# A change to a kernel

A Trainium2 kernel in raw Bass. Each change is traced through the code before it is run; then its result is given, and at the end why.

## The inputs

From the reference program:

~~~python
kernel_name = 'mk_gnn_preln_d4_gnn_r32_6e41b1'
~~~

The reference program's inputs, by name, type and shape:

~~~text
x: float32 [3125, 64]
src: int32 [103125]
dst: int32 [103125]
edge_attr_64: float32 [103125, 64]
edge_weight: float32 [103125]
edge_weight_n2: float32 [103125]
L0_gnn_W: float32 [64, 64]
L0_gnn_b: float32 [64]
L0_gnn_eps: float32 []
L1_gnn_W: float32 [64, 64]
L1_gnn_b: float32 [64]
L2_gnn_W: float32 [64, 64]
L2_gnn_b: float32 [64]
L2_gnn_deg_coeff: float32 [2]
L2_gnn_coeff_param: float32 [3]
L2_gnn_scale_param: float32 [1]
L3_gnn_W1: float32 [64, 128]
L3_gnn_b1: float32 [128]
L3_gnn_W2: float32 [128, 64]
L3_gnn_b2: float32 [64]
L3_gnn_bn_gamma: float32 [64]
L3_gnn_bn_beta: float32 [64]
~~~

## The kernel

This version passes the check below. Parts that the changes do not touch are left out, as marked.

~~~python
import numpy as np
import concourse.bass as bass
from concourse import mybir
from contextlib import ExitStack
N = 3125
E = 103125
D = 64
P = 128
HID = 128
NB = -(-N // P)
NP_ = NB * P
GROUP = 8 * P
SPAN = 64
NG = -(-E // GROUP)
NT = -(-E // P)
TPP = 7
WIN = 8
A = 8
BW = -(-N // A)
NPAIR = -(-N // (WIN * 4 * 2))
NWIN = NPAIR * 8
ROWS = A * BW
ROW_BUFS = 4
NQUAD = 2 * NPAIR // ROW_BUFS
NOWHERE = 8191
BATCH = 3
NTP = NT + BATCH + (NT + BATCH) % 2
CHANNELS = 3
LN_EPS = 1e-5
BN_EPS = 1e-5
COS_EPS = 1e-8
UNIT = 256.0
RING = 5
MOST = 2048
def gnn(nc, x_in, src_g, dst_g, src_t, dst_t, dst_n, ew_t, ew2_t, edge_attr,
        w0T, b0, eps0, w1T, b1, w2, b2, deg_coeff, coeff_param, scale_param,
        w3a, b3a, w3b, b3b, bn_gamma, bn_beta, out):
    f32, bf16, f16, i32 = mybir.dt.float32, mybir.dt.bfloat16, mybir.dt.float16, mybir.dt.int32
    ALU, ACT, AX = mybir.AluOpType, mybir.ActivationFunctionType, mybir.AxisListType
    ds = bass.ds
    ctx = ExitStack()
    with ctx:
        def sb(name, shape, dt=f32):
            return ctx.enter_context(nc.sbuf_tensor(name, shape, dt))
        def pb(name, shape):
            return ctx.enter_context(nc.psum_tensor(name, shape, f32))
        def sem(name):
            return ctx.enter_context(nc.semaphore(name))
        table = [nc.dram_tensor(f"node_table{n}", [NP_, D], f32) for n in range(3)]
        base_T = nc.dram_tensor("base_T", [NP_, ROWS], f32)
        count = nc.dram_tensor("count", [NP_, NP_], f16)
        tile_lo_d = nc.dram_tensor("tile_lo_d", [TPP * P], f32)
        tile_hi_d = nc.dram_tensor("tile_hi_d", [TPP * P], f32)
        ranges_d = nc.dram_tensor("ranges_d", [NG, 10], i32)
        deg_d = nc.dram_tensor("deg_d", [NP_], f32)
        inv_norm_d = nc.dram_tensor("inv_norm_d", [NP_], f32)
# ... lines 57 to 65 left out
        iota_node = sb("iota_node", [P, NP_])
        iota_bw = sb("iota_bw", [P, BW], f16)
        ident = sb("ident", [P, P])
        row_of = sb("row_of", [P, 1])
        row_of_i = sb("row_of_i", [P, 1], i32)
        ranges = sb("ranges", [1, NG * 10], i32)
        tile_lo = sb("tile_lo", [P, TPP])
# ... lines 73 to 81 left out
        xc = sb("xc", [P, NB, D])
# ... lines 83 to 86 left out
        deg_rows = sb("deg_rows", [NB, P])
        inv_row = sb("inv_row", [NB, P])
        idx = sb("idx", [P, ROW_BUFS, 8], i32)
        rows_in = sb("rows_in", [P, ROW_BUFS, 8 * D])
        msg_ea = sb("msg_ea", [P, 2, 8, 2 * D])
        onehot = sb("onehot", [P, 2, 8 * SPAN])
        in_window = sb("in_window", [P, 4, BATCH, WIN], f16)
        window_lhs = sb("window_lhs", [P, 4, BATCH, CHANNELS * A * WIN], f16)
        window_rhs = sb("window_rhs", [P, 4, BATCH, BW + 1], f16)
        stage = sb("stage", [P, 4, BW])
        deg_parts = sb("deg_parts", [D, NWIN])
        deg_sel = sb("deg_sel", [D, WIN])
        deg_out = sb("deg_out", [NWIN // 4, 4, WIN])
        w0 = sb("w0", [D, D])
        w1 = sb("w1", [P, D])
# ... lines 102 to 110 left out
        b_bc = sb("b_bc", [P, 3, D])
        b3a_c = sb("b3a_c", [HID, 1])
        col64 = sb("col64", [D, 8])
        coef = sb("coef", [P, 24])
        zero_h = sb("zero_h", [P, P], f16)
        zeros = sb("zeros", [P, BW + 1])
        arena = sb("arena", [P, max(NP_ + 4 * RING * BW, NTP * CHANNELS * A // 2, (RING + 3) * NP_ // 2)])
        def prep(n, dt=f32):
            v = arena[:, n * TPP * P:(n + 1) * TPP * P]
            return v if dt == f32 else v.bitcast(dt)
        edge_values = arena[:, 0:NTP * CHANNELS * A // 2].bitcast(f16).rearrange("p (c a t) -> p c a t", c=CHANNELS, a=A)
        acc_flat = acc[:, :]
        x_flat, h_flat, xc_flat = (t[:, :, :].rearrange("p b d -> p (b d)") for t in (x, h, xc))
        inv_bc = arena[:, 0:NP_]
        rings = arena[:, NP_:NP_ + 4 * RING * BW].rearrange("p (r s w) -> p r s w", r=4, s=RING)
        base_in, pos_t, clamp_t, neg_t = (rings[:, r] for r in range(4))
        count_tiles = arena[:, 0:RING * NP_ // 2].bitcast(f16).rearrange("p (s n) -> p s n", s=RING)
        sums = arena[:, RING * NP_ // 2:RING * NP_ // 2 + NP_]
        h_parts = arena[:, RING * NP_ // 2 + NP_:RING * NP_ // 2 + 3 * NP_ // 2].bitcast(f16).rearrange("p (b c) -> p b c", b=NB)
        unit = arena[:, 0:NP_].rearrange("p (b c) -> p b c", b=NB)
        hT = hT_all[0:D, :]
        unit_hi = hT_all[:, 0:NP_ // 2].bitcast(f16)
# ... lines 133 to 139 left out
        misc_flat = misc[:, :, :].rearrange("p a b -> p (a b)")
        cos_ps = [win_ps[:, 0, 0:BW], win_ps[:, 1, 0:BW], agg_ps[:, 0, 0:BW], agg_ps[:, 1, 0:BW], misc[:, 3, 0:BW]]
        prop_ps = misc[0:D, 2, 0:BW]
        sum_ps = [win_ps[:, 0, :], win_ps[:, 1, :], agg_ps[:, 0, :], agg_ps[:, 1, :], misc[:, 0, :], misc[:, 1, :],
                  misc[:, 2, 0:NP_ - 6 * 512]]
        names = ("dst_nat_in edges_in tiles_in coef_in weights_in nodes_in bounds_st bounds_ld ranges_st ranges_ld "
# ... lines 146 to 153 left out
                 "pool_ranges most_ready most_mm one_ready one_mm h_scaled "
                 "x_ready out_st dve_seq act_seq gp_seq count_pad many_ok many_mm gather_ok acc_cleared "
                 "short_ok short_mm clamp_ok unit_ready unit_done "
                 "parts_seq parts_ready count_used sum_done sums_ready").split()
        s = {n: sem(n) for n in names}
        row_in = [sem(f"row_in{i}") for i in range(ROW_BUFS)]
        gather_in = [sem(f"gather_in{i}") for i in range(2)]
        group_done = [sem(f"group_done{i}") for i in range(2)]
        attr_in = [sem(f"attr_in{i}") for i in range(ROW_BUFS)]
        ea_in = [sem(f"ea_in{i}") for i in range(2)]
        stage_st = [sem(f"stage_st{i}") for i in range(4)]
        count_ld = [sem(f"count_ld{i}") for i in range(RING)]
        base_ld = [sem(f"base_ld{i}") for i in range(RING)]
        block = ctx.enter_context(nc.Block())
        HALF = [NG - NG // 2, NG // 2]
        TR_GROUPS = -(-NB // 4)
        def bc(ap, axis, n):
            shape = list(ap.shape)
            shape.insert(axis, n)
            return ap.unsqueeze(axis).to_broadcast(shape)
        def masked(eng, value, mask):
            low = nc.s_assert_within(value & mask, 0, mask, skip_runtime_bounds_check_because="it is masked")
            return eng.snap(low)
        def load_ranges(eng, regs, it):
            eng.reg_load(regs, ranges[0:1, ds(it * 10, 10)])
            most = (N - 1, N) + 4 * (NT - 1, NT)
            return [eng.snap(r, min_val=0, max_val=m) for r, m in zip(regs, most)]
        def window_ranges(engine, k, link):
            lo_bc, hi_bc = prep(6)[0:NG, 0:NT], prep(7)[0:NG, 0:NT]
            lo_cand, end_cand = window_slots(k)
            row = window_row[:, 2 * k:2 * k + 2]
            link(engine.tensor_scalar(row[:, 0:1], row_of[:, :], 4.0 * WIN, float(k * WIN), ALU.mult, ALU.add))
            link(engine.tensor_scalar(row[:, 1:2], row[:, 0:1], WIN - 1.0, None, ALU.add))
            link(engine.tensor_scalar(lo_cand, lo_bc, row[0:NG, 1:2], None, ALU.is_le))
            link(engine.tensor_scalar(end_cand, hi_bc, row[0:NG, 0:1], None, ALU.is_ge))
            link(engine.tensor_tensor(lo_cand, lo_cand, end_cand, ALU.mult))
            link(engine.tensor_tensor(end_cand, lo_cand, iota_node[0:NG, 1:NT + 1], ALU.mult))
            link(engine.tensor_scalar(lo_cand, lo_cand, -4096.0, None, ALU.mult))
            link(engine.tensor_tensor(lo_cand, lo_cand, iota_node[0:NG, 0:NT], ALU.add))
        def window_slots(k):
            return (prep(n)[0:NG, 0:NT] for n in ((8, 9), (8, 9), (10, 11), (12, 13))[k])
        def load_clamped(eng):
            eng.wait_ge(s["clamp_ok"], 1)
            return eng.value_load(short_i[0:1, 0:1], min_val=0, max_val=P * NB * NB)
        def load_choice(eng):
            eng.wait_ge(s["gather_ok"], 1)
            return eng.value_load(gather_i[0:1, 0:1], min_val=0, max_val=NB * P * P)
        @block.sync
        def _(sp):
# ... lines 203 to 206 left out
            for n, (a, dt) in enumerate(((dst_t, i32), (src_t, i32), (dst_g, i32), (ew_t, f32), (ew2_t, f32))):
                sp.dma_start(prep(1 + n, dt)[:, 0:a.shape[1]], a).then_inc(s["tiles_in"], 16)
            sp.dma_start(src_group[:, :], src_g).then_inc(s["edges_in"], 16)
            for n, a in enumerate((deg_coeff, coeff_param, scale_param, eps0)):
                at = (0, 2, 5, 6)[n]
                sp.dma_start(coef[:, at:at + a.shape[1]], a.partition_broadcast(P)).then_inc(s["coef_in"], 16)
            sp.wait_ge(s["bounds_ok"], 1)
            for d, t in ((tile_lo_d, tile_lo), (tile_hi_d, tile_hi)):
# ... lines 215 to 219 left out
            def store_table(n):
                sp.wait_ge(s["h_ready"], n + 1)
                sp.dma_start(table[(0, 1, None, 2)[n]][:, :].rearrange("(b p) d -> p b d", p=P), h[:, :, :]).then_inc(s["table_st"], 16)
            def edges_of(it):
                first = min(it * GROUP, E - GROUP) if isinstance(it, int) else it * GROUP
                return edge_attr[ds(first, GROUP), :]
            def load_addend(it, m, quad):
                if not (isinstance(it, int) and it < ROW_BUFS):
                    sp.wait_ge(s["msg_ready"], it - ROW_BUFS + 1)
                sp.dma_start(rows_in[:, m, :], edges_of(it).rearrange("(p t) d -> p (t d)", p=P)).then_inc(attr_in[m], 16)
            def load_ea(it, half, use):
                sp.wait_ge(group_done[half], use + 1)
                sp.dma_start(msg_ea[:, half, :, D:2 * D], edges_of(it).rearrange("(p t) d -> p t d", p=P)).then_inc(ea_in[half], 16)
# ... lines 233 to 257 left out
            def store_windows(it, first, end):
                for k in range(first, end):
                    sp.wait_ge(s["staged"], it * 4 + k + 3)
                    sp.dma_start(base_T[ds(it * 32 + k * WIN, WIN), :].rearrange("d (a b) -> a d b", a=A),
                                 stage[D:P, k, :]).then_inc(stage_st[k], 16)
                    sp.dma_start(count[ds(it * 32 + k * WIN, WIN), 0:ROWS].rearrange("d (a b) -> a d b", a=A),
                                 stage_count[:, k, :]).then_inc(stage_st[k], 16)
            def feed_group(it, m, quad):
                if not isinstance(it, int) or it + ROW_BUFS < NG:
                    load_addend(it + ROW_BUFS, m, quad + 1)
                store_windows(it, 0, 1)
                load_ea(it + 2, m % 2, quad * 2 + m // 2 + 1)
                store_windows(it, 1, 4)
# ... lines 271 to 277 left out
            sp.wait_ge(s["deg_copied"], 1)
            sp.dma_start(deg_d[0:NWIN * WIN].rearrange("(j w d) -> w j d", j=4, d=WIN), deg_out[:, :, :]).then_inc(s["deg_st"], 16)
            sp.wait_ge(s["deg_st"], 32)
            sp.dma_start(deg_rows[:, :], deg_d[:].rearrange("(b p) -> b p", p=P)).then_inc(s["deg_ld"], 16)
            gather = load_choice(sp)
            def source_sums(layer, n):
                with sp.If(gather > 0):
                    store_table(n)
                with sp.Else():
                    with sp.Fori(0, NB // RING) as i:
                        for k in range(RING):
                            sp.wait_ge(s["count_used"], i * RING + layer * NB + k + 1)
                            sp.dma_start_transpose(count_tiles[:, k, :], count[:, ds(i * (RING * P) + k * P, P)]).then_inc(count_ld[k], 16)
                    sp.sem_inc(s["table_st"], 16)
            for k in range(4):
                sp.wait_ge(stage_st[k], 32 * (2 * NPAIR + 1))
            sp.wait_ge(s["count_pad"], 16)
            source_sums(0, 1)
            clamped = load_clamped(sp)
            with sp.If(clamped > 0):
                sp.wait_ge(s["inv_copied"], 1)
# ... lines 299 to 301 left out
            with sp.Fori(0, A) as a:
                for k in range(NB):
                    sp.wait_ge(s["gain_ready"], a * NB + k + 1)
                    sp.dma_start(base_in[:, k % RING, :], base_T[k * P:(k + 1) * P, ds(a * BW, BW)]).then_inc(base_ld[k % RING], 16)
            sp.wait_ge(s["prop_done"], A * NB + RING)
            source_sums(1, 3)
            sp.wait_ge(s["x_ready"], 1)
            sp.dma_start(out[0:(NB - 1) * P, :].rearrange("(b p) d -> p b d", p=P), x[:, 0:NB - 1, :]).then_inc(s["out_st"], 16)
            sp.dma_start(out[(NB - 1) * P:N, :], x[0:N - (NB - 1) * P, NB - 1, :]).then_inc(s["out_st"], 16)
            sp.wait_ge(s["out_st"], 32)
        @block.gpsimd
        def _(gp):
            acc_i = acc_flat.bitcast(i32)
            nc.gpsimd.iota(row_of_i[:, :], [[0, 1]], base=0, channel_multiplier=1).then_inc(s["iota_made"], 1)
            nc.gpsimd.iota(acc_i[:, 0:NP_], [[1, NP_]], base=0, channel_multiplier=0).then_inc(s["iota_made"], 1)
            gp.sem_inc(s["tb_ready"], RING)
            steps = [0]
            def link(ins):
                steps[0] += 1
                ins.then_inc(s["gp_seq"], 1)
                gp.wait_ge(s["gp_seq"], steps[0])
# ... lines 323 to 330 left out
            def gather_group(p, it, buf, signal, **add):
                nc.gpsimd.tensor_copy(idx[:, buf, :], src_group[:, ds(it * 8, 8)]).then_inc(s["idx_ready"], 1)
                gp.wait_ge(s["idx_ready"], p * NG + it + 1 if isinstance(it, int) else gp.snap(groups, min_val=0) + 1)
                gp.reg_add(groups, groups, 1)
                for j in range(8):
                    nc.gpsimd.indirect_dma_start(
                        rows_in[:, buf, j * D:(j + 1) * D], None, table[p][:, :],
                        bass.IndirectOffsetOnAxis(ap=idx[:, buf, j:j + 1], axis=0), **add).then_inc(signal[buf], 16)
            def add_group(it, m, quad):
                gp.wait_ge(attr_in[m], quad * 16 + 16)
                gather_group(0, it, m, row_in, compute_op=ALU.add)
            def gather_pass(p):
                def one(it, half, use):
                    gp.wait_ge(group_done[half], HALF[half] * p + 1 + use)
                    gather_group(p, it, half, gather_in)
                gp.wait_ge(s["table_st"], 16 * (p + 1))
                with gp.Fori(0, NG // 2) as i:
                    one(i * 2, 0, i)
                    one(i * 2 + 1, 1, i)
                one(NG - 1, 0, NG // 2)
# ... lines 351 to 370 left out
        def _(act):
            done = [0]
            def link(ins):
                done[0] += 1
                ins.then_inc(s["act_seq"], 1)
                act.wait_ge(s["act_seq"], done[0])
            act.sem_inc(s["staged"], 2)
            def std(n):
                act.wait_ge(s["var_ready"], n + 1)
                nc.scalar.activation(stat[:, 2, :], stat[:, 1, :], ACT.Sqrt).then_inc(s["std_ready"], 1)
# ... lines 381 to 387 left out
            def take_transposed(n):
                for q in range(TR_GROUPS):
                    w = min(4, NB - 4 * q) * P
                    act.wait_ge(s["tr_ready"], n * TR_GROUPS + q + 1)
                    nc.scalar.copy(hT[:, q * 512:q * 512 + w], misc[0:D, q % 3, 0:w]).then_inc(s["tr_taken"], 1)
            take_transposed(0)
            def relu_group(m, quad):
                act.wait_ge(row_in[m], quad * P + P)
                act.wait_ge(group_done[m % 2], quad * 2 + m // 2 + 1)
                nc.scalar.activation(msg_ea[:, m % 2, :, 0:D], rows_in[:, m, :].rearrange("p (t d) -> p t d", d=D),
                                     ACT.Relu).then_inc(s["msg_ready"], 1)
            def take_windows(it, first, end):
                for k in range(first, end):
                    act.wait_ge(s["win_done"], it * 4 + k + 1)
                    nc.scalar.copy(deg_parts[:, ds(it * 4 + k, 1)], win_ps[0:D, k % 2, BW:BW + 1])
                    act.wait_ge(stage_st[k], it * 32 + 32)
                    nc.scalar.copy(stage_count[:, k, :], win_ps[0:D, k % 2, 0:BW])
                    nc.scalar.copy(stage[D:P, k, :], win_ps[D:P, k % 2, 0:BW]).then_inc(s["staged"], 1)
            def finish_group(it, m, quad):
                take_windows(it, 0, 1)
                relu_group((m + 1) % ROW_BUFS, quad + (m + 1) // ROW_BUFS)
                take_windows(it, 1, 4)
# ... lines 410 to 417 left out
            act.wait_ge(s["deg_mm"], 1)
            nc.scalar.copy(deg_out[:, :, :].rearrange("w j d -> w (j d)"), win_ps[0:NWIN // 4, 0, 0:4 * WIN]).then_inc(s["deg_copied"], 1)
            gather = load_choice(act)
            def take_sums(layer):
                with act.If(gather > 0):
                    pass
                with act.Else():
                    for j in range(0, 7, 2):
                        act.wait_ge(s["sum_done"], layer * 7 + j + 1)
                        w = sum_ps[j].shape[-1]
                        nc.scalar.copy(sums[:, j * 512:j * 512 + w], sum_ps[j]).then_inc(s["sums_ready"], 1)
            std(1)
            take_transposed(1)
            take_sums(0)
            std(2)
            take_transposed(2)
# ... lines 434 to 436 left out
            with act.If(clamped > 0):
# ... lines 438 to 440 left out
                with act.Fori(0, A) as a:
                    for k in range(NB):
# ... lines 443 to 445 left out
                        nc.scalar.activation(pos_t[:, k % RING, :], cos_ps[k % RING], ACT.Relu, scale=coef[:, 12:13])
                        nc.scalar.activation(neg_t[:, k % RING, :], cos_ps[k % RING], ACT.Relu, scale=coef[:, 13:14]).then_inc(s["pn_ready"], 1)
                    act.wait_ge(s["prop_done"], a * NB + NB + RING)
                    nc.scalar.copy(acc_flat[0:D, ds(a * BW, BW)], prop_ps).then_inc(s["prop_taken"], 1)
# ... lines 450 to 475 left out
        def _(dve):
            done = [0]
            def link(ins):
                done[0] += 1
                ins.then_inc(s["dve_seq"], 1)
                dve.wait_ge(s["dve_seq"], done[0])
# ... lines 482 to 492 left out
            v.tensor_copy(iota_bw[:, :], iota_node[:, 0:BW])
            v.memset(agg_ps[:, :, :], 0.0)
            link(v.tensor_scalar(ident[:, :], iota_node[:, 0:P], row_of[:, :], None, ALU.is_equal))
            v.memset(acc_flat, 0.0)
            v.tensor_reduce(deg_sel[:, :], ident[0:D, 0:D].rearrange("p (a d) -> p d a", d=WIN), AX.X, ALU.add).then_inc(s["ident_ok"], 1)
            dve.wait_ge(s["dst_nat_in"], 16)
            nat = prep(0, i32).rearrange("p (t e) -> p t e", t=TPP)
            v.tensor_reduce(tile_lo[:, :], nat, AX.X, ALU.min)
            v.tensor_reduce(tile_hi[:, :], nat, AX.X, ALU.max).then_inc(s["bounds_ok"], 1)
            def layernorm_relu(n):
                link(v.tensor_reduce(stat[:, 0, :], x[:, :, :], AX.X, ALU.add))
                link(v.tensor_scalar(stat[:, 0, :], stat[:, 0, :], 1.0 / D, None, ALU.mult))
                link(v.tensor_tensor(xc[:, :, :], x[:, :, :], bc(stat[:, 0, :], 2, D), ALU.subtract))
                link(v.tensor_tensor(h_flat, xc_flat, xc_flat, ALU.mult))
                link(v.tensor_reduce(stat[:, 1, :], h[:, :, :], AX.X, ALU.add))
                v.tensor_scalar(stat[:, 1, :], stat[:, 1, :], 1.0 / D, LN_EPS, ALU.mult, ALU.add).then_inc(s["var_ready"], 1)
                dve.wait_ge(s["std_ready"], n + 1)
                link(v.reciprocal(stat[:, 3, :], stat[:, 2, :]))
                v.scalar_tensor_tensor(h[:, :, :], xc[:, :, :], 0.0, bc(stat[:, 3, :], 2, D), ALU.max, ALU.mult).then_inc(s["h_ready"], 1)
                dve.wait_ge(s["h_ready"], n + 1)
            dve.wait_ge(s["nodes_in"], 32)
            layernorm_relu(0)
# ... lines 515 to 560 left out
            def take_ranges(k):
                lo, end = ends_f[:, 2 + 2 * k:3 + 2 * k], ends_f[:, 3 + 2 * k:4 + 2 * k]
                lo_cand, end_cand = window_slots(k)
                v.tensor_reduce(end, end_cand, AX.X, ALU.max)
                link(v.tensor_reduce(lo, lo_cand, AX.X, ALU.min))
                link(v.tensor_scalar(lo_cand[:, 0:1], lo, 0.0, 4096.0, ALU.is_lt, ALU.mult))
                link(v.tensor_tensor(lo, lo, lo_cand[:, 0:1], ALU.add))
                link(v.tensor_scalar(lo, lo, float(NT - 1), None, ALU.min))
                link(v.tensor_scalar(lo_cand[:, 0:1], lo, 1.0, None, ALU.add))
                link(v.tensor_tensor(end, end, lo_cand[:, 0:1], ALU.max))
# ... lines 571 to 610 left out
            def take_agg(n, rows, signal):
                total = acc_flat[0:rows, ds(dve.snap(prev, min_val=0, max_val=NP_), SPAN)]
                buf = masked(dve, (n + 1), 1)
                dve.wait_ge(s["agg_done"], n + 1)
                dve.wait_ge(s["agg_taken"], n + 1)
                v.tensor_tensor(total, total, agg_ps[0:rows, ds(buf, 1), 0:SPAN].rearrange("p o m -> p (o m)"), ALU.add).then_inc(signal, 1)
            def onehots(it, first, end, rows):
                with dve.Fori(first, end, SPAN) as b:
                    n = dve.snap(aggs, min_val=0)
                    buf = masked(dve, n, 1)
                    v.tensor_tensor(onehot[:, ds(buf, 1), :].rearrange("p o (t n) -> p (o t) n", t=8),
                                    bc(iota_node[:, ds(b, SPAN)], 1, 8),
                                    bc(dst_group[:, ds(it * 8, 8)], 2, SPAN), ALU.is_equal).then_inc(s["oh_ready"], 1)
                    take_agg(n, rows, s["agg_taken"])
                    dve.reg_mov(prev, b)
                    dve.reg_add(aggs, aggs, 1)
# ... lines 627 to 640 left out
            def group(p, it, windows):
                r = load_ranges(dve, regs, it)
                onehots(it, r[0], r[1], P if p == 0 else D)
                for k in range(4 if windows else 0):
                    window_visits(it, k, r[2 + 2 * k], r[3 + 2 * k])
            def edge_pass(p):
                rows = P if p == 0 else D
                dve.reg_mov(prev, NP_)
                n_pairs = NPAIR if p == 0 else NG // 2
                with dve.Fori(0, n_pairs) as i:
                    group(p, i * 2, p == 0)
                    group(p, i * 2 + 1, p == 0)
                for it in range(2 * n_pairs, NG):
                    group(p, it, False)
                take_agg(dve.snap(aggs, min_val=0), rows, s["pass_done"])
                dve.wait_ge(s["pass_done"], p + 1)
            edge_pass(0)
            dve.wait_ge(s["tr_taken"], TR_GROUPS)
            v.scalar_tensor_tensor(hT[:, :], hT[:, :], coef[0:D, 15:16], acc_flat[0:D, 0:NP_], ALU.mult, ALU.add).then_inc(s["z_ready"], 1)
            dve.wait_ge(s["deg_ld"], 16)
            link(v.tensor_scalar(many[:, :], deg_rows[:, :], float(MOST), None, ALU.is_gt))
            v.tensor_reduce(many_blocks[:, :], many[:, :], AX.X, ALU.add).then_inc(s["many_ok"], 1)
            dve.wait_ge(s["mm_ready"], 1)
            node_ps = misc_flat[:, 0:NB * D].rearrange("p (b d) -> p b d", d=D)
            link(v.tensor_tensor(xc[:, :, :], node_ps, bc(b_bc[:, 0, :], 1, NB), ALU.add))
            dve.wait_ge(s["many_mm"], 1)
            v.tensor_copy(gather_i[:, :], win_ps[0:1, 1, P:P + 1]).then_inc(s["gather_ok"], 1)
            v.tensor_scalar(w1[D:P, :], w1[D:P, :], 1.0 / MOST, None, ALU.mult)
            v.tensor_scalar(w3[D:P, :], w3[D:P, :], 1.0 / MOST, None, ALU.mult)
            link(v.tensor_scalar(rdeg[:, :], win_ps[:, 1, 0:NB], 1.0, None, ALU.add))
            v.reciprocal(rdeg[:, :], rdeg[:, :])
            link(v.scalar_tensor_tensor(x_flat, xc_flat, 0.0, x_flat, ALU.max, ALU.add))
            dve.wait_ge(s["table_st"], 16)
            layernorm_relu(1)
            gather = load_choice(dve)
            def source_sums(layer):
                with dve.If(gather > 0):
                    v.memset(acc_flat[0:D, :], 0.0).then_inc(s["acc_cleared"], 1)
                    dve.wait_ge(s["acc_cleared"], layer + 1)
                    edge_pass(layer + 1)
                    v.memset(sums[D:P, :], 0.0)
                    v.tensor_copy(sums[0:D, :], acc_flat[0:D, 0:NP_]).then_inc(s["sums_ready"], 7)
                with dve.Else():
                    v.tensor_copy(h_parts[:, :, 0:D], h[:, :, :]).then_inc(s["parts_seq"], 1)
                    dve.wait_ge(s["parts_seq"], 2 * layer + 1)
                    v.tensor_tensor(xc[:, :, :], h[:, :, :], h_parts[:, :, 0:D], ALU.subtract).then_inc(s["parts_seq"], 1)
                    dve.wait_ge(s["parts_seq"], 2 * layer + 2)
                    v.tensor_scalar(h_parts[:, :, D:P], xc[:, :, :], float(MOST), None, ALU.mult).then_inc(s["parts_ready"], 1)
                    for j in range(1, 7, 2):
                        dve.wait_ge(s["sum_done"], layer * 7 + j + 1)
                        v.tensor_copy(sums[:, j * 512:(j + 1) * 512], sum_ps[j]).then_inc(s["sums_ready"], 1)
            source_sums(0)
            dve.wait_ge(s["mm_ready"], 2)
            link(v.tensor_tensor(xc[:, :, :], node_ps, bc(rdeg[:, :], 2, D), ALU.mult))
            link(v.tensor_tensor(xc[:, :, :], xc[:, :, :], bc(b_bc[:, 1, :], 1, NB), ALU.add))
            link(v.tensor_tensor(x_flat, x_flat, xc_flat, ALU.add))
            dve.wait_ge(s["table_st"], 32)
            layernorm_relu(2)
            dve.wait_ge(s["mm_ready"], 3)
            v.tensor_tensor(h[:, :, :], node_ps, bc(b_bc[:, 2, :], 1, NB), ALU.add).then_inc(s["wh_ready"], 1)
            dve.wait_ge(s["wh_ready"], 1)
            link(v.tensor_tensor(xc_flat, h_flat, h_flat, ALU.mult))
            v.tensor_reduce(stat[:, 0, :], xc[:, :, :], AX.X, ALU.add).then_inc(s["norm2_ready"], 1)
            dve.wait_ge(s["norm_ready"], 1)
            link(v.tensor_scalar(stat[:, 1, :], stat[:, 1, :], 1e-30, None, ALU.max))
# ... lines 706 to 710 left out
            def clamp(a, k):
                dve.wait_ge(s["tb_ready"], a * NB + k + 1)
                v.tensor_scalar(clamp_t[:, k % RING, :], inv_bc[:, ds(a * BW, BW)], stat[:, 2, k:k + 1], 1.0 / COS_EPS,
                                ALU.mult, ALU.min).then_inc(s["clamp_ready"], 1)
            def combine(a, k):
                dve.wait_ge(s["pn_ready"], a * NB + k + 1)
                pos = pos_t[:, k % RING, :]
                v.tensor_tensor(pos, pos, neg_t[:, k % RING, :], ALU.subtract).then_inc(s["sub_done"], 1)
                dve.wait_ge(s["tb_ready"], a * NB + k + 1 + RING)
                dve.wait_ge(s["sub_done"], a * NB + k + 1)
                v.tensor_tensor(pos, pos, base_in[:, k % RING, :], ALU.mult).then_inc(s["gain_ready"], 1)
            def weigh(a, k):
                dve.wait_ge(s["pn_ready"], a * NB + k + 1)
                pos = pos_t[:, k % RING, :]
                v.scalar_tensor_tensor(pos, cos_ps[k % RING], coef[:, 17:18], pos, ALU.mult, ALU.add).then_inc(s["sub_done"], 1)
            def gain(a, k):
                dve.wait_ge(base_ld[k % RING], (a * (NB // RING) + k // RING + 1) * 16)
                dve.wait_ge(s["sub_done"], a * NB + k + 1)
                pos = pos_t[:, k % RING, :]
                v.tensor_tensor(pos, pos, base_in[:, k % RING, :], ALU.mult).then_inc(s["gain_ready"], 1)
# ... lines 731 to 774 left out
            dve.wait_ge(s["bn_tr"], 1)
            v.tensor_tensor(x[:, :, :], x[:, :, :], node_ps, ALU.add).then_inc(s["x_ready"], 1)
        @block.tensor
        def _(pe):
# ... lines 779 to 785 left out
            pe.wait_ge(s["most_ready"], 1)
            nc.tensor.transpose(misc[0:1, 3, 0:P], base_most[:, 0:1], ident[:, :]).then_inc(s["most_mm"], 1)
            pe.wait_ge(s["one_ready"], 1)
            mm(misc[:, 3, P:P + 1], lhsT=ones_row[:, :], rhs=base_most[0:1, 1:2], start=True, stop=True).then_inc(s["one_mm"], 1)
            pe.wait_ge(s["weights_in"], 16 * 15)
            pe.sem_inc(s["count_used"], RING)
            pe.wait_ge(s["ranges_ld"], 16)
            def transpose_nodes(n):
                for q in range(TR_GROUPS):
                    if n * TR_GROUPS + q >= 3:
                        pe.wait_ge(s["tr_taken"], n * TR_GROUPS + max(q - 2, 0))
                    for b in range(4 * q, min(4 * q + 4, NB)):
                        last = nc.tensor.transpose(misc[0:D, q % 3, (b % 4) * P:(b % 4 + 1) * P], h[:, b, :], ident[:, :])
                    last.then_inc(s["tr_ready"], 1)
            def node_product(w):
                for b in range(NB):
                    last = mm(misc_flat[:, b * D:(b + 1) * D], lhsT=hT[:, b * P:(b + 1) * P], rhs=w[:, :], start=True, stop=True)
                last.then_inc(s["mm_ready"], 1)
            regs = [pe.alloc_register(f"pe_range{n}") for n in range(10)]
            visit = pe.alloc_register("pe_visit")
# ... lines 806 to 846 left out
            def edge_pass(p):
                n_pairs = NPAIR if p == 0 else NG // 2
                with pe.Fori(0, n_pairs) as i:
                    group(p, i * 2, 0, i, p == 0)
                    group(p, i * 2 + 1, 1, i, p == 0)
                for it in range(2 * n_pairs, NG):
                    group(p, it, it % 2, it // 2, False)
            pe.wait_ge(s["h_ready"], 1)
            transpose_nodes(0)
            edge_pass(0)
            pe.wait_ge(s["staged"], 2 + NWIN)
            for j in range(4):
                w = NWIN // 4
                last = mm(win_ps[0:w, 0, j * WIN:(j + 1) * WIN], lhsT=deg_parts[:, j * w:(j + 1) * w], rhs=deg_sel[:, :], start=True, stop=True)
            last.then_inc(s["deg_mm"], 1)
            pe.wait_ge(s["z_ready"], 1)
            node_product(w0)
            pe.wait_ge(s["many_ok"], 1)
            nc.tensor.transpose(win_ps[:, 1, 0:NB], deg_rows[:, :], ident[0:NB, 0:NB])
            mm(win_ps[0:1, 1, P:P + 1], lhsT=many_blocks[:, :], rhs=many_blocks[:, :], start=True, stop=True).then_inc(s["many_mm"], 1)
            pe.wait_ge(s["h_ready"], 2)
            transpose_nodes(1)
            gather = load_choice(pe)
            def source_sums(layer):
                with pe.If(gather > 0):
                    edge_pass(layer + 1)
                with pe.Else():
                    pe.wait_ge(s["parts_ready"], layer + 1)
                    pe.wait_ge(s["tr_taken"], (2, 4)[layer] * TR_GROUPS)
                    for j in range(7):
                        w = sum_ps[j].shape[-1]
                        mm(sum_ps[j], lhsT=zero_h[:, :], rhs=zeros[:, 0:w // 2].bitcast(f16), start=True, stop=False)
                    with pe.Fori(0, NB // RING) as i:
                        for k in range(RING):
                            pe.wait_ge(count_ld[k], i * 16 + 16 * (NB // RING * layer + 1))
                            for j in range(7):
                                w = sum_ps[j].shape[-1]
                                last = mm(sum_ps[j], lhsT=h_parts[:, ds(i * RING + k, 1), :].rearrange("p o m -> p (o m)"),
                                          rhs=count_tiles[:, k, j * 512:j * 512 + w], start=False, stop=False)
                            last.then_inc(s["count_used"], 1)
                    for j in range(7):
                        mm(sum_ps[j][:, 0:1], lhsT=zero_h[:, :], rhs=zero_h[:, 0:1], start=False, stop=True).then_inc(s["sum_done"], 1)
                pe.wait_ge(s["sums_ready"], 7 * layer + 7)
            source_sums(0)
            pe.wait_ge(s["tr_taken"], 2 * TR_GROUPS)
            for b in range(NB):
                mm(misc_flat[:, b * D:(b + 1) * D], lhsT=hT[:, b * P:(b + 1) * P], rhs=w1[0:D, :], start=True, stop=False)
                last = mm(misc_flat[:, b * D:(b + 1) * D], lhsT=sums[:, b * P:(b + 1) * P], rhs=w1[:, :], start=False, stop=True)
            last.then_inc(s["mm_ready"], 1)
            pe.wait_ge(s["h_ready"], 3)
            transpose_nodes(2)
            pe.wait_ge(s["tr_taken"], 3 * TR_GROUPS)
            node_product(w2s)
            pe.wait_ge(s["short_ok"], 1)
            mm(win_ps[0:1, 0, 0:1], lhsT=short[:, :], rhs=short[:, :], start=True, stop=True).then_inc(s["short_mm"], 1)
            def propagate(a, k, wh):
                if k == 0:
                    pe.wait_ge(s["prop_taken"], a + 1)
                pe.wait_ge(s["gain_ready"], a * NB + k + 1 + RING)
                mm(prop_ps, lhsT=wh[:, k, :], rhs=pos_t[:, k % RING, :], start=k == 0, stop=k == NB - 1).then_inc(s["prop_done"], 1)
            pe.sem_inc(s["prop_taken"], 1)
            clamped = load_clamped(pe)
# ... lines 909 to 960 left out
def _by_group(a, pad=None):
    whole = (NG - 1) * GROUP
    tail = a[E - GROUP:].copy()
    if pad is not None:
        tail[:whole - (E - GROUP)] = pad
    full = np.concatenate([a[:whole], tail])
    return np.ascontiguousarray(full.reshape(NG, P, 8).transpose(1, 0, 2).reshape(P, NG * 8))
def _by_tile(a, pad):
    full = np.full(NT * P, pad, a.dtype)
    full[:E] = a
    return np.ascontiguousarray(full.reshape(NT, P).T)
def _natural(a, pad):
    full = np.full(TPP * P * P, pad, a.dtype)
    full[:E] = a
    return full.reshape(P, TPP * P)
def kernel(x, src, dst, edge_attr_64, edge_weight, edge_weight_n2, L0_gnn_W, L0_gnn_b, L0_gnn_eps,
# ... lines 977 to 1000 left out
    args = {k: nc.dram_tensor(f"{k}_dram", a.shape, mybir.dt.from_np(a.dtype), kind="ExternalInput").ap()
            for k, a in inputs.items()}
    out = nc.dram_tensor("out_dram", (N, D), mybir.dt.float32, kind="ExternalOutput").ap()
# ... lines 1004 to 1007 left out
~~~

## The check

Each version is built for the chip and then run in the instruction-level simulator with its race detector on. The run must end, and the outputs must be finite and agree with the reference within bounds. A version can fail by a data race, a semaphore race, a deadlock, NaN or inf, wrong values, a read of memory that it has not written, or a refusal by the build. The simulator fills memory that was never written with NaN and refuses most reads of bytes that still belong to an earlier tile.

## Change 1, to the kernel above

~~~diff
--- before.py
+++ after.py
@@ -31,6 +31,7 @@
 COS_EPS = 1e-8
 UNIT = 256.0
 RING = 5
+COUNT_BUFS = 10
 MOST = 2048
 def gnn(nc, x_in, src_g, dst_g, src_t, dst_t, dst_n, ew_t, ew2_t, edge_attr,
         w0T, b0, eps0, w1T, b1, w2, b2, deg_coeff, coeff_param, scale_param,
@@ -66,6 +67,7 @@
         iota_node = sb("iota_node", [P, NP_])
         iota_bw = sb("iota_bw", [P, BW], f16)
         ident = sb("ident", [P, P])
+        ident_h = sb("ident_h", [P, P], f16)
         row_of = sb("row_of", [P, 1])
         row_of_i = sb("row_of_i", [P, 1], i32)
         ranges = sb("ranges", [1, NG * 10], i32)
@@ -87,12 +89,10 @@
         deg_rows = sb("deg_rows", [NB, P])
         inv_row = sb("inv_row", [NB, P])
         idx = sb("idx", [P, ROW_BUFS, 8], i32)
-        rows_in = sb("rows_in", [P, ROW_BUFS, 8 * D])
-        msg_ea = sb("msg_ea", [P, 2, 8, 2 * D])
-        onehot = sb("onehot", [P, 2, 8 * SPAN])
+        pass_room = sb("pass_room", [P, ROW_BUFS * 8 * D + 2 * 8 * 2 * D + 2 * 8 * SPAN])
         in_window = sb("in_window", [P, 4, BATCH, WIN], f16)
-        window_lhs = sb("window_lhs", [P, 4, BATCH, CHANNELS * A * WIN], f16)
-        window_rhs = sb("window_rhs", [P, 4, BATCH, BW + 1], f16)
+        lhs_words, rhs_words = (4 * BATCH * n // 2 for n in (CHANNELS * A * WIN, BW + 1))
+        visit_room = sb("visit_room", [P, lhs_words + rhs_words])
         stage = sb("stage", [P, 4, BW])
         deg_parts = sb("deg_parts", [D, NWIN])
         deg_sel = sb("deg_sel", [D, WIN])
@@ -114,7 +114,13 @@
         coef = sb("coef", [P, 24])
         zero_h = sb("zero_h", [P, P], f16)
         zeros = sb("zeros", [P, BW + 1])
-        arena = sb("arena", [P, max(NP_ + 4 * RING * BW, NTP * CHANNELS * A // 2, (RING + 3) * NP_ // 2)])
+        arena = sb("arena", [P, max(NP_ + 4 * RING * BW, NTP * CHANNELS * A // 2, 8 * NP_ // 2)])
+        rows_words, msg_words = ROW_BUFS * 8 * D, 2 * 8 * 2 * D
+        rows_in = pass_room[:, 0:rows_words].rearrange("p (s n) -> p s n", s=ROW_BUFS)
+        msg_ea = pass_room[:, rows_words:rows_words + msg_words].rearrange("p (s t n) -> p s t n", s=2, t=8)
+        onehot = pass_room[:, rows_words + msg_words:].rearrange("p (s n) -> p s n", s=2)
+        window_lhs = visit_room[:, 0:lhs_words].bitcast(f16).rearrange("p (k t n) -> p k t n", k=4, t=BATCH)
+        window_rhs = visit_room[:, lhs_words:].bitcast(f16).rearrange("p (k t n) -> p k t n", k=4, t=BATCH)
         def prep(n, dt=f32):
             v = arena[:, n * TPP * P:(n + 1) * TPP * P]
             return v if dt == f32 else v.bitcast(dt)
@@ -124,9 +130,12 @@
         inv_bc = arena[:, 0:NP_]
         rings = arena[:, NP_:NP_ + 4 * RING * BW].rearrange("p (r s w) -> p r s w", r=4, s=RING)
         base_in, pos_t, clamp_t, neg_t = (rings[:, r] for r in range(4))
-        count_tiles = arena[:, 0:RING * NP_ // 2].bitcast(f16).rearrange("p (s n) -> p s n", s=RING)
-        sums = arena[:, RING * NP_ // 2:RING * NP_ // 2 + NP_]
-        h_parts = arena[:, RING * NP_ // 2 + NP_:RING * NP_ // 2 + 3 * NP_ // 2].bitcast(f16).rearrange("p (b c) -> p b c", b=NB)
+        tile_words = NP_ // 2
+        count_tiles = [room[:, n * tile_words:(n + 1) * tile_words].bitcast(f16)
+                       for room, n in [(visit_room, n) for n in range(2)] + [(pass_room, n) for n in range(3)]
+                       + [(arena, n) for n in range(5)]]
+        sums = arena[:, 5 * tile_words:5 * tile_words + NP_]
+        h_parts = arena[:, 5 * tile_words + NP_:6 * tile_words + NP_].bitcast(f16).rearrange("p (b c) -> p b c", b=NB)
         unit = arena[:, 0:NP_].rearrange("p (b c) -> p b c", b=NB)
         hT = hT_all[0:D, :]
         unit_hi = hT_all[:, 0:NP_ // 2].bitcast(f16)
@@ -154,7 +163,7 @@
                  "pool_ranges most_ready most_mm one_ready one_mm h_scaled "
                  "x_ready out_st dve_seq act_seq gp_seq count_pad many_ok many_mm gather_ok acc_cleared "
                  "short_ok short_mm clamp_ok unit_ready unit_done "
-                 "parts_seq parts_ready count_used sum_done sums_ready").split()
+                 "parts_seq parts_ready count_used diag_ok sum_done sums_ready").split()
         s = {n: sem(n) for n in names}
         row_in = [sem(f"row_in{i}") for i in range(ROW_BUFS)]
         gather_in = [sem(f"gather_in{i}") for i in range(2)]
@@ -162,7 +171,7 @@
         attr_in = [sem(f"attr_in{i}") for i in range(ROW_BUFS)]
         ea_in = [sem(f"ea_in{i}") for i in range(2)]
         stage_st = [sem(f"stage_st{i}") for i in range(4)]
-        count_ld = [sem(f"count_ld{i}") for i in range(RING)]
+        count_ld = [sem(f"count_ld{i}") for i in range(COUNT_BUFS)]
         base_ld = [sem(f"base_ld{i}") for i in range(RING)]
         block = ctx.enter_context(nc.Block())
         HALF = [NG - NG // 2, NG // 2]
@@ -192,6 +201,15 @@
             link(engine.tensor_tensor(lo_cand, lo_cand, iota_node[0:NG, 0:NT], ALU.add))
         def window_slots(k):
             return (prep(n)[0:NG, 0:NT] for n in ((8, 9), (8, 9), (10, 11), (12, 13))[k])
+        def count_loop(eng, step):
+            whole = NB // COUNT_BUFS
+            with eng.Fori(0, whole) as i:
+                for k in range(COUNT_BUFS):
+                    step(i * COUNT_BUFS + k, k, i)
+            for q in range(whole * COUNT_BUFS, NB):
+                step(q, q % COUNT_BUFS, whole)
+        def count_loads(k, layer, use):
+            return (layer * len(range(k, NB, COUNT_BUFS)) + use + 1) * 16
         def load_clamped(eng):
             eng.wait_ge(s["clamp_ok"], 1)
             return eng.value_load(short_i[0:1, 0:1], min_val=0, max_val=P * NB * NB)
@@ -280,19 +298,20 @@
             sp.wait_ge(s["deg_st"], 32)
             sp.dma_start(deg_rows[:, :], deg_d[:].rearrange("(b p) -> b p", p=P)).then_inc(s["deg_ld"], 16)
             gather = load_choice(sp)
-            def source_sums(layer, n):
-                with sp.If(gather > 0):
-                    store_table(n)
-                with sp.Else():
-                    with sp.Fori(0, NB // RING) as i:
-                        for k in range(RING):
-                            sp.wait_ge(s["count_used"], i * RING + layer * NB + k + 1)
-                            sp.dma_start_transpose(count_tiles[:, k, :], count[:, ds(i * (RING * P) + k * P, P)]).then_inc(count_ld[k], 16)
-                    sp.sem_inc(s["table_st"], 16)
+            def load_count(layer, q, k):
+                first = layer == 1 and isinstance(q, int) and q < COUNT_BUFS
+                sp.wait_ge(s["count_used"], NB + COUNT_BUFS if first else layer * NB + q + 1)
+                sp.dma_start_transpose(count_tiles[k], count[:, ds(q * P, P)]).then_inc(count_ld[k], 16)
             for k in range(4):
                 sp.wait_ge(stage_st[k], 32 * (2 * NPAIR + 1))
             sp.wait_ge(s["count_pad"], 16)
-            source_sums(0, 1)
+            with sp.If(gather > 0):
+                store_table(1)
+            with sp.Else():
+                count_loop(sp, lambda q, k, use: load_count(0, q, k))
+                sp.sem_inc(s["table_st"], 16)
+                for q in range(COUNT_BUFS // 2):
+                    load_count(1, q, q)
             clamped = load_clamped(sp)
             with sp.If(clamped > 0):
                 sp.wait_ge(s["inv_copied"], 1)
@@ -304,7 +323,17 @@
                     sp.wait_ge(s["gain_ready"], a * NB + k + 1)
                     sp.dma_start(base_in[:, k % RING, :], base_T[k * P:(k + 1) * P, ds(a * BW, BW)]).then_inc(base_ld[k % RING], 16)
             sp.wait_ge(s["prop_done"], A * NB + RING)
-            source_sums(1, 3)
+            with sp.If(gather > 0):
+                store_table(3)
+            with sp.Else():
+                for q in range(COUNT_BUFS // 2, COUNT_BUFS):
+                    load_count(1, q, q)
+                with sp.Fori(1, NB // COUNT_BUFS) as i:
+                    for k in range(COUNT_BUFS):
+                        load_count(1, i * COUNT_BUFS + k, k)
+                for q in range(NB // COUNT_BUFS * COUNT_BUFS, NB):
+                    load_count(1, q, q % COUNT_BUFS)
+                sp.sem_inc(s["table_st"], 16)
             sp.wait_ge(s["x_ready"], 1)
             sp.dma_start(out[0:(NB - 1) * P, :].rearrange("(b p) d -> p b d", p=P), x[:, 0:NB - 1, :]).then_inc(s["out_st"], 16)
             sp.dma_start(out[(NB - 1) * P:N, :], x[0:N - (NB - 1) * P, NB - 1, :]).then_inc(s["out_st"], 16)
@@ -420,14 +449,16 @@
             gather = load_choice(act)
             def take_sums(layer):
                 with act.If(gather > 0):
-                    pass
+                    if layer == 0:
+                        take_transposed(1)
                 with act.Else():
+                    if layer == 0:
+                        act.sem_inc(s["tr_taken"], TR_GROUPS)
                     for j in range(0, 7, 2):
                         act.wait_ge(s["sum_done"], layer * 7 + j + 1)
                         w = sum_ps[j].shape[-1]
                         nc.scalar.copy(sums[:, j * 512:j * 512 + w], sum_ps[j]).then_inc(s["sums_ready"], 1)
             std(1)
-            take_transposed(1)
             take_sums(0)
             std(2)
             take_transposed(2)
@@ -493,6 +524,7 @@
             v.tensor_copy(iota_bw[:, :], iota_node[:, 0:BW])
             v.memset(agg_ps[:, :, :], 0.0)
             link(v.tensor_scalar(ident[:, :], iota_node[:, 0:P], row_of[:, :], None, ALU.is_equal))
+            v.tensor_copy(ident_h[:, :], ident[:, :])
             v.memset(acc_flat, 0.0)
             v.tensor_reduce(deg_sel[:, :], ident[0:D, 0:D].rearrange("p (a d) -> p d a", d=WIN), AX.X, ALU.add).then_inc(s["ident_ok"], 1)
             dve.wait_ge(s["dst_nat_in"], 16)
@@ -656,19 +688,19 @@
                 dve.wait_ge(s["pass_done"], p + 1)
             edge_pass(0)
             dve.wait_ge(s["tr_taken"], TR_GROUPS)
-            v.scalar_tensor_tensor(hT[:, :], hT[:, :], coef[0:D, 15:16], acc_flat[0:D, 0:NP_], ALU.mult, ALU.add).then_inc(s["z_ready"], 1)
+            v.scalar_tensor_tensor(hT, hT, coef[0:D, 15:16], acc_flat[0:D, 0:NP_], ALU.mult, ALU.add).then_inc(s["z_ready"], 1)
             dve.wait_ge(s["deg_ld"], 16)
             link(v.tensor_scalar(many[:, :], deg_rows[:, :], float(MOST), None, ALU.is_gt))
             v.tensor_reduce(many_blocks[:, :], many[:, :], AX.X, ALU.add).then_inc(s["many_ok"], 1)
-            dve.wait_ge(s["mm_ready"], 1)
-            node_ps = misc_flat[:, 0:NB * D].rearrange("p (b d) -> p b d", d=D)
-            link(v.tensor_tensor(xc[:, :, :], node_ps, bc(b_bc[:, 0, :], 1, NB), ALU.add))
             dve.wait_ge(s["many_mm"], 1)
             v.tensor_copy(gather_i[:, :], win_ps[0:1, 1, P:P + 1]).then_inc(s["gather_ok"], 1)
             v.tensor_scalar(w1[D:P, :], w1[D:P, :], 1.0 / MOST, None, ALU.mult)
             v.tensor_scalar(w3[D:P, :], w3[D:P, :], 1.0 / MOST, None, ALU.mult)
             link(v.tensor_scalar(rdeg[:, :], win_ps[:, 1, 0:NB], 1.0, None, ALU.add))
             v.reciprocal(rdeg[:, :], rdeg[:, :])
+            dve.wait_ge(s["mm_ready"], 1)
+            node_ps = misc_flat[:, 0:NB * D].rearrange("p (b d) -> p b d", d=D)
+            link(v.tensor_tensor(xc[:, :, :], node_ps, bc(b_bc[:, 0, :], 1, NB), ALU.add))
             link(v.scalar_tensor_tensor(x_flat, xc_flat, 0.0, x_flat, ALU.max, ALU.add))
             dve.wait_ge(s["table_st"], 16)
             layernorm_relu(1)
@@ -679,13 +711,23 @@
                     dve.wait_ge(s["acc_cleared"], layer + 1)
                     edge_pass(layer + 1)
                     v.memset(sums[D:P, :], 0.0)
-                    v.tensor_copy(sums[0:D, :], acc_flat[0:D, 0:NP_]).then_inc(s["sums_ready"], 7)
+                    if layer == 0:
+                        dve.wait_ge(s["tr_taken"], 2 * TR_GROUPS)
+                        v.tensor_tensor(sums[0:D, :], acc_flat[0:D, 0:NP_], hT, ALU.add).then_inc(s["sums_ready"], 7)
+                    else:
+                        v.tensor_copy(sums[0:D, :], acc_flat[0:D, 0:NP_]).then_inc(s["sums_ready"], 7)
                 with dve.Else():
                     v.tensor_copy(h_parts[:, :, 0:D], h[:, :, :]).then_inc(s["parts_seq"], 1)
                     dve.wait_ge(s["parts_seq"], 2 * layer + 1)
                     v.tensor_tensor(xc[:, :, :], h[:, :, :], h_parts[:, :, 0:D], ALU.subtract).then_inc(s["parts_seq"], 1)
                     dve.wait_ge(s["parts_seq"], 2 * layer + 2)
                     v.tensor_scalar(h_parts[:, :, D:P], xc[:, :, :], float(MOST), None, ALU.mult).then_inc(s["parts_ready"], 1)
+                    if layer == 0:
+                        def own(q, k, use):
+                            dve.wait_ge(count_ld[k], count_loads(k, 0, use))
+                            diagonal = count_tiles[k][:, ds(q * P, P)]
+                            v.tensor_tensor(diagonal, diagonal, ident_h[:, :], ALU.add).then_inc(s["diag_ok"], 1)
+                        count_loop(dve, own)
                     for j in range(1, 7, 2):
                         dve.wait_ge(s["sum_done"], layer * 7 + j + 1)
                         v.tensor_copy(sums[:, j * 512:(j + 1) * 512], sum_ps[j]).then_inc(s["sums_ready"], 1)
@@ -788,7 +830,7 @@
             pe.wait_ge(s["one_ready"], 1)
             mm(misc[:, 3, P:P + 1], lhsT=ones_row[:, :], rhs=base_most[0:1, 1:2], start=True, stop=True).then_inc(s["one_mm"], 1)
             pe.wait_ge(s["weights_in"], 16 * 15)
-            pe.sem_inc(s["count_used"], RING)
+            pe.sem_inc(s["count_used"], COUNT_BUFS)
             pe.wait_ge(s["ranges_ld"], 16)
             def transpose_nodes(n):
                 for q in range(TR_GROUPS):
@@ -859,39 +901,43 @@
                 w = NWIN // 4
                 last = mm(win_ps[0:w, 0, j * WIN:(j + 1) * WIN], lhsT=deg_parts[:, j * w:(j + 1) * w], rhs=deg_sel[:, :], start=True, stop=True)
             last.then_inc(s["deg_mm"], 1)
-            pe.wait_ge(s["z_ready"], 1)
-            node_product(w0)
             pe.wait_ge(s["many_ok"], 1)
             nc.tensor.transpose(win_ps[:, 1, 0:NB], deg_rows[:, :], ident[0:NB, 0:NB])
             mm(win_ps[0:1, 1, P:P + 1], lhsT=many_blocks[:, :], rhs=many_blocks[:, :], start=True, stop=True).then_inc(s["many_mm"], 1)
-            pe.wait_ge(s["h_ready"], 2)
-            transpose_nodes(1)
+            pe.wait_ge(s["z_ready"], 1)
+            node_product(w0)
             gather = load_choice(pe)
             def source_sums(layer):
                 with pe.If(gather > 0):
+                    if layer == 0:
+                        pe.wait_ge(s["h_ready"], 2)
+                        transpose_nodes(1)
                     edge_pass(layer + 1)
                 with pe.Else():
+                    if layer == 0:
+                        pe.sem_inc(s["tr_ready"], TR_GROUPS)
                     pe.wait_ge(s["parts_ready"], layer + 1)
                     pe.wait_ge(s["tr_taken"], (2, 4)[layer] * TR_GROUPS)
                     for j in range(7):
                         w = sum_ps[j].shape[-1]
                         mm(sum_ps[j], lhsT=zero_h[:, :], rhs=zeros[:, 0:w // 2].bitcast(f16), start=True, stop=False)
-                    with pe.Fori(0, NB // RING) as i:
-                        for k in range(RING):
-                            pe.wait_ge(count_ld[k], i * 16 + 16 * (NB // RING * layer + 1))
-                            for j in range(7):
-                                w = sum_ps[j].shape[-1]
-                                last = mm(sum_ps[j], lhsT=h_parts[:, ds(i * RING + k, 1), :].rearrange("p o m -> p (o m)"),
-                                          rhs=count_tiles[:, k, j * 512:j * 512 + w], start=False, stop=False)
-                            last.then_inc(s["count_used"], 1)
+                    def product(q, k, use):
+                        if layer == 0:
+                            pe.wait_ge(s["diag_ok"], q + 1)
+                        else:
+                            pe.wait_ge(count_ld[k], count_loads(k, 1, use))
+                        for j in range(7):
+                            w = sum_ps[j].shape[-1]
+                            last = mm(sum_ps[j], lhsT=h_parts[:, ds(q, 1), :].rearrange("p o m -> p (o m)"),
+                                      rhs=count_tiles[k][:, j * 512:j * 512 + w], start=False, stop=False)
+                        last.then_inc(s["count_used"], 1)
+                    count_loop(pe, product)
                     for j in range(7):
                         mm(sum_ps[j][:, 0:1], lhsT=zero_h[:, :], rhs=zero_h[:, 0:1], start=False, stop=True).then_inc(s["sum_done"], 1)
                 pe.wait_ge(s["sums_ready"], 7 * layer + 7)
             source_sums(0)
-            pe.wait_ge(s["tr_taken"], 2 * TR_GROUPS)
             for b in range(NB):
-                mm(misc_flat[:, b * D:(b + 1) * D], lhsT=hT[:, b * P:(b + 1) * P], rhs=w1[0:D, :], start=True, stop=False)
-                last = mm(misc_flat[:, b * D:(b + 1) * D], lhsT=sums[:, b * P:(b + 1) * P], rhs=w1[:, :], start=False, stop=True)
+                last = mm(misc_flat[:, b * D:(b + 1) * D], lhsT=sums[:, b * P:(b + 1) * P], rhs=w1[:, :], start=True, stop=True)
             last.then_inc(s["mm_ready"], 1)
             pe.wait_ge(s["h_ready"], 3)
             transpose_nodes(2)
~~~

### Trace

1. The diff in order.
 - `COUNT_BUFS = 10` and `ident_h` (f16, 256 bytes a partition) are new.
 - `rows_in`, `msg_ea`, `onehot` become views of `pass_room`; `window_lhs`, `window_rhs` become views of `visit_room`.
 - `count_tiles` becomes ten tiles: 2 in `visit_room`, 3 in `pass_room`, 5 in `arena`.
 - There are ten `count_ld` semaphores, a new `diag_ok`, and helpers `count_loop` and `count_loads`.
 - SP has a ten-slot load loop; five layer-1 tiles are loaded before the cosine phase and the other twenty after it.
 - ACT and PE do transposes 1 only in the gather branch; the other branch uses `sem_inc` on `tr_taken` and `tr_ready`.
 - DVE makes `ident_h`, reads `node_ps` later, and adds the identity to tile diagonals. In the gather branch it adds hT.
 - PE moves `many_mm` before `node_product(w0)`, waits on `diag_ok`, and drops the hT term of the w1 product.

2. Sizes. NB=25, NP_=3200, so a tile is 1600 words.
 - `pass_room` has 2048+2048+1024=5120 words against 4800 needed.
 - `visit_room` has 4·3·192/2=1152 plus 4·3·392/2=2352, giving 3504 against 3200.
 - `arena` is max(11020, 9720, 12800)=12800. Tiles take 0..8000, `sums` 8000..11200, `h_parts` 11200..12800, exactly full.
 SBUF grows by only 256 bytes; the total cannot be formed from the printed lines.

3. Transpose destination. The Trainium skill (DMA: Bandwidth & Descriptors) asks for 2-byte data and a 32-byte aligned SBUF destination. Tiles step by 6400 bytes = 200·32, so alignment depends on each room's base. The bases depend on the allocator and on hidden tensors; nothing printed makes them misaligned. This is a residual doubt.

4. Can layer-0 loads overwrite rooms still used by pass 0? Windows cover groups 0..97 (NPAIR=49), but groups 98..100 still use `pass_room`. SP first waits `deg_copied`; ACT gives it after `deg_mm`, which PE issues after all of `edge_pass(0)` and after `staged` ≥ 394. Matmuls complete in program order, so reads of `onehot` and `msg_ea` are over. `load_choice(sp)` then needs `gather_ok`, which DVE gives after the pass's last `take_agg`. ACT's relus fed those matmuls. Window operands were read before `win_done`, hence before `stage_st`. The tail of SP's own feed and `window_visits` are partly left out; the drained chain covers what is printed.

5. Slot counting, layer 0. PE starts `count_used` at 10. Loads q=0..9 wait for 1..10 and pass. q=10 (slot 0) waits 11, which is product 0 done. q=20 waits 21, product 10 done. DVE waits `count_ld[k]` 16, 32, and 48 for slots 0..4; slots 5..9 stop at 32. A slot is refilled only after its product, which follows `diag_ok`, which follows DVE's wait and write. No two loads share a `count_ld` in flight.

6. Layer 1. The first ten loads wait 35, all 25 layer-0 products. q=10 waits 36, layer-1 product 0. q=20 waits 46, product 10. PE waits `count_loads(k,1,use)`: slot 0 has 3 earlier loads, so 64, 80, 96; slot 5 has 2, so 48, 64. SP's totals match: slot 0 six loads, slot 5 four. A wrong constant per slot would have hung here; `len(range(k, NB, COUNT_BUFS))` gives 3 and 2 correctly.

7. Early layer-1 tiles 0..4 lie in `visit_room` and `pass_room`, not in `arena`. `inv_bc`, `unit` and `rings` are in `arena`. Tiles 5..9 are loaded after `prop_done` ≥ 205, the former point for that region. No printed line of the cosine phase names a room view; hidden lines are not guessed at.

8. Does the early wait for 35 hold up DVE's `table_st` ≥ 32? `sp.sem_inc(s["table_st"], 16)` stands before those loads. Could that increment instead meet DVE's earlier wait for 16? It follows load 24, which needs products, which need `parts_ready`, issued after that wait. Ordered.

9. Circular wait in layer 0? DVE gives `parts_ready`, then enters `own`. PE needs `parts_ready` and `tr_taken` ≥ 14; ACT supplies 7 by `sem_inc` on top of 7. PE then waits `diag_ok` q+1. SP loads ten ahead without PE progress. ACT waits `sum_done`, DVE's odd copies follow. The chain advances.

10. `tr_ready` and `tr_taken` after the skip. Both become 14. `transpose_nodes(2)` q=0 waits 14, q=3 waits 15; ACT waits 15..21 on `tr_ready`. Both sequencer increments follow `load_choice`; `gather_ok` follows DVE's `tr_taken` ≥ 7, so all round-0 waits are finished. No ambiguous increment. Layer 1 asks 28 = rounds 0, 1, 2, 3.

11. Removed waits. PE's `h_ready` 2 in the else branch is covered by `parts_ready`. PE's `tr_taken` 14 before the w1 product guarded hT, no longer read there, and in the gather branch also ACT's reads of `misc`, now covered by DVE's wait for 14 ahead of the `sums_ready` that PE waits for. The gather branch adds hT after DVE's own wait for 14, and ACT's `take_transposed(1)` is in the same branch.

12. Reordered node work. PE: `deg_mm`, `many_ok`, `many_mm`, `z_ready`, product. DVE gives `z_ready` before `many_ok`, and waits `many_mm` before `mm_ready`; no cycle. DVE reads `win_ps` bank 1 while PE writes `misc`, distinct banks. Sum groups start over `win_ps`, `agg_ps` and `misc` only after `parts_ready`, behind DVE's linked reads of `rdeg` and `node_ps`. ACT's read of bank 0 precedes `deg_copied`, hence `deg_ld`.

13. Values. Tile q has source q·128+p on partition p and destination along columns; `ds(q * P, P)` with the identity adds exactly the self term. Rows 0:D gain h_hi, rows D:P gain 2048·h_lo, and `w1[D:P]` is scaled by 1/2048, so the product equals the former hT term closely. In f16 a count of 2048 plus 1 would round, but ordinary pair counts are tiny.

14. Same-engine order. `ident_h` is copied after the linked `ident`, and many later linked DVE operations complete in FIFO order before `own`. The f16 `tensor_tensor` in SBUF is legal. PE reads `diagonal` after a completion increment. `0 + use` has the form of `HALF[half] * p + 1 + use`, so the expression builds. `Fori(1, 2)` makes one trip, columns 1280..2560, in bounds.

15. Weighing. The riskiest access is the transposing DMA into `pass_room`, with groups 98..100 late; `deg_copied` and `load_choice(sp)` close it. Alignment of room bases and hidden users remain. The forecast is a pass.

Verdict before the run: it passes the check (chance of passing: 84 in 100).

### Result

The version passed the check.

## Why change 1 passed

A near version failed with a data race:

~~~text
RaceCondition: Single-core race (core 0)
WRITE(visit_room) without proper synchronization with prior op READ(visit_room) which is PE instruction #4413, but this WRITE is only synchronized with PE instructions through #4384. The current op is SDMA packets on HWDGE queue of SP (qSPDynamicHW) engines 0,1,2,3,4,5,6,7,8,9,10,11,12,13,14,15 (#1060 on engine 0).
Prior Instruction I-6095 :  PE Matmult wait:S[diag_ok]>=21 out=[dt.float32@win_ps_set:[[1024, 128], [1, 512]]] in=[dt.float16@visit_room_set:[[7008, 128], [1, 512]], dt.float16@arena_set+24960:[[25600, 128], [1, 128]]] start_tensor_calc=False stop_tensor_calc=False tile_size=(128, 128) tile_position=(0, 0) 
[cut]
~~~

From that version to this one:

~~~diff
--- before.py
+++ after.py
@@ -300,5 +300,6 @@
             gather = load_choice(sp)
             def load_count(layer, q, k):
-                sp.wait_ge(s["count_used"], layer * NB + q + 1)
+                first = layer == 1 and isinstance(q, int) and q < COUNT_BUFS
+                sp.wait_ge(s["count_used"], NB + COUNT_BUFS if first else layer * NB + q + 1)
                 sp.dma_start_transpose(count_tiles[k], count[:, ds(q * P, P)]).then_inc(count_ld[k], 16)
             for k in range(4):
~~~

The weakest place is the reload of a count tile when layer 1 begins. 25 is no multiple of the ten slots, so layer 0's last loads, q=20..24, use slots 0..4. Layer 1's first loads use the same slots. `count_used` starts at 10, so product q is done at 11+q.

The near version waited `layer * NB + q + 1`. For layer 1, q=0 that is 26, which only proves product 15. Slot 0 was still to be read by product 20, done at 31. Slots 0..4 waited 26..30 and needed 31..35; slots 5..9 waited 31..35 and needed 26..30.

The message fits. The PE Matmult waits `S[diag_ok]>=21`, so it is product 20, and it reads `visit_room` at its start, slot 0. Each product has seven matmuls. From the last of product 15 to the first of product 20 is 4·7+1=29, and 4413−4384=29.

This version waits `NB + COUNT_BUFS` = 35, all 25 products, for the first ten loads. From q=10 on, `NB + q + 1` is exactly layer-1 product q−10. The rule, that a DMA overwriting a slot that another engine reads needs a wait covering the slot's last reader, is shown by the message; the counts come from the code. With `RING` = 5 the old formula held, because 5 divides 25.

On a chip. No chip run of this version is shown, and a pass in the simulator leaves that open.

The trace in hindsight. Step 6 decided it: "The first ten loads wait 35, all 25 layer-0 products". It did not say that the plain formula would give 26 against a needed 31. Step 15 named another access as the riskiest, the DMA into `pass_room` after groups 98..100; step 4 closes that one. One side remark in step 6 is too broad: "A wrong constant per slot would have hung here" holds only for a constant that is too large. With 2 for slot 0, PE would wait 64 at layer-1 product 10, which the load of q=0 already gives, so it could read the tile before the load of q=10 landed: a race. The remark carries no weight in the verdict.

The pass leaves no objection in the simulator to the room bases of step 3 or to the use of the rooms in the cosine phase of step 7; both rested on left-out lines, as did part of step 4. "ordinary pair counts are tiny" in step 13 is a guess about the inputs. The near version's message names a PE product that waits on `diag_ok`, so that run did not take the gather branch; this version differs only in a wait and likely did not either.

To carry over. When a ring of buffers is resized and its loop is repeated, check whether the slot count divides the trip count; if it does not, recompute for each slot the semaphore value that proves its last reader of the previous round.
